# A change to a kernel

A Trainium2 kernel in raw Bass. Each change is traced through the code before it is run; then its result is given, and at the end why.

## The inputs

From the reference program:

~~~python
kernel_name = 'mk_seq_preln_d1_jaxref_r8_72a439'
_drawn_inputs = setup_inputs
def setup_inputs(seed: int=0):
    np.random.seed(seed)
    _w = jnp.asarray
    def _L0_attn_setup():
        import jax, jax.numpy as jnp
        import numpy as np
        B, N, D = (4, 512, 128)
        H, F = (16, 128)
        HD = D // H
        key = jax.random.key(seed)
        k1, k2, k3, k4, k5 = jax.random.split(key, 5)
        x = jax.random.normal(k1, (B, N, D), dtype=jnp.float32)
        W_qkv = jax.random.normal(k2, (3 * D, D), dtype=jnp.float32) * np.sqrt(2.0 / D)
        proj = jax.random.normal(k3, (H, HD, F), dtype=jnp.float32) / np.sqrt(HD)
        W_out = jax.random.normal(k4, (D, D), dtype=jnp.float32) * np.sqrt(2.0 / D)
        b_out = jnp.zeros((D,), dtype=jnp.float32)
        return {'x': x, 'W_qkv': W_qkv, 'proj': proj, 'W_out': W_out, 'b_out': b_out}
    _L0_attn_in = _L0_attn_setup()
    def _L0_ffn_setup():
        import jax, jax.numpy as jnp
        import numpy as np
        EMBED_DIM = 128
        HIDDEN_DIM = 512
        NUM_EXPERTS = 8
        TOP_K = 2
        key = jax.random.key(seed)
        ks = jax.random.split(key, 4)
        std1 = float(np.sqrt(2.0 / EMBED_DIM))
        std2 = float(np.sqrt(2.0 / HIDDEN_DIM))
        x = jax.random.normal(ks[0], (1, 256, EMBED_DIM), dtype=jnp.float32)
        w_router = jax.random.normal(ks[1], (EMBED_DIM, NUM_EXPERTS), dtype=jnp.float32) * 0.02
        w1 = jax.random.normal(ks[2], (NUM_EXPERTS, EMBED_DIM, HIDDEN_DIM), dtype=jnp.float32) * std1
        b1 = jnp.zeros((NUM_EXPERTS, HIDDEN_DIM), dtype=jnp.float32)
        w2 = jax.random.normal(ks[3], (NUM_EXPERTS, HIDDEN_DIM, EMBED_DIM), dtype=jnp.float32) * std2
        b2 = jnp.zeros((NUM_EXPERTS, EMBED_DIM), dtype=jnp.float32)
        return {'x': x, 'w_router': w_router, 'w1': w1, 'b1': b1, 'w2': w2, 'b2': b2}
    _L0_ffn_in = _L0_ffn_setup()
    _d = {'L0_attn_x': _L0_attn_in['x'], 'L0_attn_W_qkv': _L0_attn_in['W_qkv'], 'L0_attn_proj': _L0_attn_in['proj'], 'L0_attn_W_out': _L0_attn_in['W_out'], 'L0_attn_b_out': _L0_attn_in['b_out'], 'L0_ffn_w_router': _L0_ffn_in['w_router'], 'L0_ffn_w1': _L0_ffn_in['w1'], 'L0_ffn_b1': _L0_ffn_in['b1'], 'L0_ffn_w2': _L0_ffn_in['w2'], 'L0_ffn_b2': _L0_ffn_in['b2']}
    _x0 = _d['L0_attn_x']
    _d['L0_attn_x'] = jax.random.normal(jax.random.fold_in(jax.random.key(seed), 1), (8, 256, 128), dtype=_x0.dtype)
    del _x0
    return _d
def setup_inputs(seed=0):
    import zlib
    import numpy as np
    out = dict(_drawn_inputs(seed))
    spreads = {'L0_attn_b_out': (0.0, 0.1), 'L0_ffn_b1': (0.0, 0.377), 'L0_ffn_b2': (0.0, 0.378)}
    factors = {}
    for name, (base, spread) in spreads.items():
        noise = np.random.default_rng([zlib.crc32(name.encode()), seed]).standard_normal(out[name].shape)
        drawn = base * np.exp(spread * noise) if base else spread * noise
        out[name] = jnp.asarray(drawn.astype(out[name].dtype))
    for name, factor in factors.items():
        out[name] = (out[name] * factor).astype(out[name].dtype)
    return out
~~~

## The kernel

This version passes the check below. Parts that the changes do not touch are left out, as marked.

~~~python
import math
from contextlib import ExitStack
import concourse.bass as bass
from concourse import mybir
F32 = mybir.dt.float32
F32R = mybir.dt.float32r
BF16 = mybir.dt.bfloat16
U32 = mybir.dt.uint32
I32 = mybir.dt.int32
ALU = mybir.AluOpType
ACT = mybir.ActivationFunctionType
AX = mybir.AxisListType
P = 128
D = 128
B, N = 8, 256
T = B * N // P
TPB = N // P
H, HD, F = 16, 8, 128
G = 4
HG = H // G
KS = 97
U = 16
RING = 4
# ... lines 24 to 27 left out
E, HID = 8, 512
C = HID // P
# ... lines 30 to 32 left out
RT = 4
NR = T // RT
ROW = 130
# ... lines 36 to 41 stand in the diff
XS = 6
WS = 4
YS = 4
GS = 3
MS = 4
# ... lines 47 to 55 stand in the diff
            return ctx.enter_context(nc.sbuf_tensor(name, shape, dt))
        def ps(name, shape):
            return ctx.enter_context(nc.psum_tensor(name, shape, F32))
        def sem(name):
            return ctx.enter_context(nc.semaphore(name))
        ident_s = sb("ident_s", [P, P])
# ... lines 62 to 70 left out
        b2_s = sb("b2_s", [E, D])
        upper_s = sb("upper_s", [P, P])
        upper_b = sb("upper_b", [P, P], BF16)
        ones_b = sb("ones_b", [P, P], BF16)
        cv = sb("cv", [P, CV_COLS])
        dest_s = sb("dest_s", [P, 2, T], U32)
# ... lines 77 to 79 left out
        x_all = sb("x_all", [P, T, D])
# ... lines 81 to 85 left out
        v_all = sb("v_all", [P, T, D])
        v_z = sb("v_z", [P, 2, TPB, H, 2 * SLOT])
        stack = sb("stack", [P, 2, G, 2, N], F32R)
        exps = sb("exps", [P, RING, 512])
# ... lines 90 to 97 left out
        mv2 = sb("mv2", [P, TPB, 2])
        rstd2 = sb("rstd2", [P, TPB])
        xn2 = sb("xn2", [P, 2, 2, RT, ROW])
        xn2T = sb("xn2T", [D, 2, N])
        lmax = sb("lmax", [P, T])
        ls = sb("ls", [P, T, E])
        lexp = sb("lexp", [P, T, E])
        lsum = sb("lsum", [P, T])
# ... lines 106 to 110 left out
        mask = sb("mask", [P, T, E], BF16)
        run = sb("run", [P, NR, E], BF16)
        part = sb("part", [P, E])
        rank_s = sb("rank_s", [P, RT, E])
        prod = sb("prod", [P, RT, 2, E])
# ... lines 116 to 121 stand in the diff
        rowf = sb("rowf", [P, NB])
        rowi = sb("rowi", [P, NB], I32)
        ei = sb("ei", [P, NB], I32)
        tag = sb("tag", [P, MS, 2, 2])
        b1_blk = sb("b1_blk", [P, WS, C])
        endi = sb("endi", [P, E], I32)
        xn = feats[:, 0:2, :].rearrange("p k (j d) -> p k j d", d=D)
        proj_raw = feats[0:KS - 1, 4:8, :].rearrange("p a n -> p (a n)")
        xnT = exps[:, 0:2, :]
# ... lines 131 to 141 stand in the diff
        tag_u = tag[:].bitcast(U32)
        gate = of_spare(T * E).rearrange("p (t e) -> p t e", e=E)
        over = of_spare(E * E).rearrange("p (e j) -> p e j", e=E)
        past = of_spare(NB * E).rearrange("p (k e) -> p k e", e=E)
        pastn = of_spare(NB * E).rearrange("p (k e) -> p k e", e=E)
# ... lines 147 to 154 left out
        gel_lo = [lo_flat[:, 2 * GT * k:2 * GT * (k + 1)].rearrange("p (a n) -> p a n", n=GT) for k in range(GS)]
        x_hi = [hi_flat[:, 2 * GT * GS + BT * k:2 * GT * GS + BT * (k + 1)] for k in range(WS)]
# ... lines 157 to 163 stand in the diff
        def cvec_of(name):
            return cv[:, CV[name][0]:CV[name][1]]
        feat_ps = ps("feat_ps", [P, RING, 512])
        kv_ps = ps("kv_ps", [P, 512])
        at_ps = ps("at_ps", [P, 512])
        mix_ps = ps("mix_ps", [P, 512])
        x_ps = ps("x_ps", [P, 512])
        y_ps = [mix_ps[:].rearrange("p (j n) -> p j n", j=2), at_ps[:].rearrange("p (j n) -> p j n", j=2)]
# ... lines 172 to 177 stand in the diff
        projw_in = sem("projw_in")
# ... lines 179 to 205 left out
        atT_sb = sem("atT_sb")
# ... lines 207 to 214 left out
        y_back = [sem(f"y_back_{g}") for g in range(NG)]
# ... lines 216 to 222 left out
        l2_rstd = sem("l2_rstd")
        l2_xn = sem("l2_xn")
        xn2T_ps = sem("xn2T_ps")
        xn2T_sb = sem("xn2T_sb")
        logit_mm = sem("logit_mm")
        whi_done = sem("whi_done")
        wlo_done = sem("wlo_done")
# ... lines 230 to 236 left out
        rank_done = sem("rank_done")
        pos_done = sem("pos_done")
# ... lines 239 to 247 stand in the diff
        filled = sem("filled")
        gate_done = sem("gate_done")
        gateT_ps = sem("gateT_ps")
        gateT_sb = sem("gateT_sb")
        bias_mm = sem("bias_mm")
        bias_done = sem("bias_done")
        w1_in = [sem(f"w1_in_{s}") for s in range(WS)]
# ... lines 255 to 257 left out
        xlo_done = sem("xlo_done")
        hid_mm = sem("hid_mm")
        gelu_done = sem("gelu_done")
# ... lines 261 to 266 left out
        y_sent = [sem(f"y_sent_{s}") for s in range(YS)]
# ... lines 268 to 275 left out
        def _(sp):
# ... lines 277 to 308 left out
            for b in range(2, B):
# ... lines 310 to 312 left out
                stack_batch(b)
# ... lines 314 to 320 stand in the diff
                s = k % WS
                if k >= WS:
                    sp.wait_ge(hid_mm, C * (k - WS + 1))
                    sp.wait_ge(gelu_done, C * (k - WS + 1))
                e = sp.value_load(ei[0:1, k:k + 1], min_val=0, max_val=E - 1)
                sp.dma_start(w1_slot_f[s], w1_f[:, bass.ds(e, 1), :, :]).then_inc(w1_in[s], 16)
                sp.dma_start(b1_blk[:, s, :], b1_s[:, bass.ds(e, 1), :]).then_inc(w1_in[s], 16)
            def rows_of(k):
                s = k % XS
                if k >= XS:
                    sp.wait_ge(xT_mm, k - XS + 1)
                    sp.wait_ge(tag_done, k - XS + 1)
# ... lines 333 to 361 stand in the diff
                sp.dma_start(ov[:, g * per:(g + 1) * per, :], x_b[:, g * per:(g + 1) * per, :]).then_inc(stored, 16)
            sp.wait_ge(stored, 16 * NG)
        @block.gpsimd
        def _(pool):
# ... lines 366 to 389 left out
            def v_z_of(b):
                pool.wait_ge(v_done, b // 2 + 1)
                if b >= 2:
                    pool.wait_ge(feat_used, b * U - (2 * U - 8))
# ... lines 394 to 404 stand in the diff
                    pool.wait_ge(xn2T_ps, b - 3)
                    pool.wait_ge(xn2_twice, b - 3)
                    for c in range(2):
                        pool.wait_ge(sent[c], 16 * RT * (b // 2 - 1))
                for j in range(TPB):
# ... lines 410 to 417 stand in the diff
                                   ALU.subtract).then_inc(wlo_done, 1)
                pool.tensor_tensor(w2[:, e, :, 1, :], w_raw[:, e % 2, 1, :].rearrange("p (c d) -> p c d", d=D),
                                   w2[:, e, :, 0, :].bitcast(F32), ALU.subtract).then_inc(wlo_done, 1)
            def send(r, c):
                t0, t1 = tiles_of(r)
                pool.wait_ge(gates_done, r + 1)
                pool.wait_ge(pos_done, r + 1)
                pool.wait_ge(dest_set, 4 * (r + 1))
                if c:
                    pool.wait_ge(xn2_twice, 2 * (r + 1))
                else:
                    pool.wait_ge(l2_xn, t1)
                for t in range(t0, t1):
                    pool.indirect_dma_start(out=xg, out_offset=bass.IndirectOffsetOnAxis(posu[:, t, c:c + 1], 0),
                                            in_=xn2[:, r % 2, c, t - t0, :], in_offset=None, bounds_check=XG_ROWS - 1,
                                            oob_is_err=False).then_inc(sent[c], 16)
            v_z_of(0)
            for b in range(B):
                if b >= 2:
                    norm_of(b - 2)
                if b + 1 < B:
                    v_z_of(b + 1)
                if b == 0:
                    pool.wait_ge(consts_in, 16 * CONSTS)
                    pool.wait_ge(ln_xn, T)
# ... lines 443 to 454 stand in the diff
            for k in range(NB):
                s = k % YS
                pool.wait_ge(tag_done, k + 1)
                for j in range(2):
                    pool.wait_ge(yout_done, 2 * k + j + 1)
                    pool.indirect_dma_start(out=y2, out_offset=bass.IndirectOffsetOnAxis(tag_u[:, k % MS, j, 0:1], 0),
                                            in_=y_out[s][:, j, :], in_offset=None, bounds_check=2 * T * P - 1,
                                            oob_is_err=False).then_inc(y_sent[s], 16)
        @block.vector
        def _(dve):
# ... lines 465 to 470 left out
            def norm_of(c):
                dve.wait_ge(ln_rstd, c + 1)
                if c >= 2:
                    dve.wait_ge(xnT_ps, c - 1)
                for j in range(TC):
                    t = c * TC + j
                    dve.tensor_scalar(xn[:, c % 2, j, :], x_all[:, t, :], mv[:, t, 0:1], rstd[:, t:t + 1],
                                      ALU.subtract, ALU.mult).then_inc(ln_xn, 1)
            def lo_of(c):
                dve.wait_ge(hi_done, c + 1)
                cs = slice(c * TC * P, (c + 1) * TC * P)
                dve.tensor_tensor(qk_lo[:, :, cs], feat_ps[:, 2 * (c % 2):2 * (c % 2) + 2, :],
# ... lines 483 to 488 stand in the diff
            stats_of(1)
            norm_of(0)
# ... lines 491 to 529 left out
            def link(ins):
                nonlocal steps
                steps += 1
                ins.then_inc(route, 1)
            def linked():
                dve.wait_ge(route, steps)
            def over_experts(a, n):
                return a.rearrange("p (t o) -> p t o", o=1).to_broadcast((P, n, E))
# ... lines 538 to 552 left out
            def top_index_of(r):
                t0, t1 = tiles_of(r)
                dve.wait_ge(topped, r + 1)
                for t in range(t0, t1):
                    ins = dve.max_index(topi[:, t, :], top8[:, t, :], ls[:, t, :])
                link(ins)
            def topf_of(r):
                t0, t1 = tiles_of(r)
                linked()
                link(dve.tensor_copy(topf[:, t0:t1, :], topi[:, t0:t1, 0:2]))
# ... lines 563 to 606 left out
            def rsum_of(r):
                t0, t1 = tiles_of(r)
                linked()
                link(dve.reciprocal(lsum[:, t0:t1], lsum[:, t0:t1]))
            def gates_of(r):
                t0, t1 = tiles_of(r)
                linked()
                if r >= 2:
                    for c in range(2):
# ... lines 616 to 624 stand in the diff
                    if b * U + u >= FR:
# ... lines 626 to 641 left out
                    if b in (4, 6) and u in behind:
                        behind[u]((b - 4) // 2)
                    if b >= 1 and u == 15:
# ... lines 645 to 669 stand in the diff
            top_of(r)
            top_index_of(r)
            topf_of(r)
# ... lines 673 to 678 stand in the diff
            posu_of(r)
# ... lines 680 to 720 stand in the diff
                    dve.wait_ge(hid_mm, C * (k - WS + 1))
                dve.tensor_tensor(x_lo[k % WS], xT_ps[k % 2][:, 0:BT], x_hi[k % WS].bitcast(F32),
                                  ALU.subtract).then_inc(xlo_done, 1)
            def gel_hi_of(k):
                dve.wait_ge(gelu_done, C * k + 2)
# ... lines 726 to 761 left out
            y_of(NB - 2)
# ... lines 763 to 768 stand in the diff
                dve.tensor_tensor(x_g[:, g, :], y_in[:, g, 1, :], x_g[:, g, :], ALU.add).then_inc(res_done, 1)
        @block.scalar
        def _(act):
            def xnT_of(c):
# ... lines 773 to 775 left out
                act.copy(xnT[:, c % 2, :], xnT_bank(c)[:]).then_inc(xnT_sb, 1)
# ... lines 777 to 796 left out
            def atT_of(b):
                act.wait_ge(feat_used, b * U + U)
                act.copy(atT[:], at_ps[:]).then_inc(atT_sb, 1)
            def attnT_of(b):
                act.wait_ge(attnT_ps, b + 1)
                act.copy(attnT[:], at_ps[:, 0:N]).then_inc(attnT_sb, 1)
            def xn2T_of(b):
# ... lines 804 to 810 stand in the diff
                if b >= 4:
                    act.wait_ge(sent[1], 16 * RT * (b // 2 - 1))
                act.copy(xn2[:, k, 1, at:at + TPB, 0:D], xn2[:, k, 0, at:at + TPB, 0:D]).then_inc(xn2_twice, 1)
            def lexp_of(r):
                t0, t1 = tiles_of(r)
                act.wait_ge(shifted, r + 1)
                act.activation(lexp[:, t0:t1, :], ls[:, t0:t1, :], ACT.Exp).then_inc(lexp_done, 1)
                act.wait_ge(topped, r + 1)
                act.activation(etop[:, t0:t1, :], top8[:, t0:t1, 0:2], ACT.Exp).then_inc(lexp_done, 1)
            act.wait_ge(pool_set, 6)
            for b in range(B):
                k = b % 2
                for u in range(U):
# ... lines 824 to 826 left out
                    if b == 0 and u == 1:
# ... lines 828 to 836 stand in the diff
                        if u == 2:
                            act.copy(w1[:, b, 0, :], w_raw[:, k, 0, :]).then_inc(whi_done, 1)
# ... lines 839 to 841 left out
                    if u == 11:
                        act.wait_ge(feat_used, b * U + 8)
                        act.copy(kvT[:], kv_ps[:, 0:2 * F]).then_inc(kvT_sb, 1)
                    if b >= 1 and u == 12:
                        attnT_of(b - 1)
                    if u == 13:
                        act.wait_ge(kvz_ps, b + 1)
                        src = kv_ps[:, 2 * F:4 * F].rearrange("p (s h l c) -> p l s h c", s=2, h=HG, l=2)
                        dst = kv_z[:].rearrange("p (s l h) c -> p l s h c", s=2, l=2)
# ... lines 851 to 858 stand in the diff
            attnT_of(B - 1)
            xn2T_of(B - 1)
# ... lines 861 to 869 stand in the diff
                    act.wait_ge(hid_mm, C * (k - WS + 1))
                act.copy(x_hi[k % WS], xT_ps[k % 2][:, 0:BT]).then_inc(xhi_done, 1)
            def y_hi_of(k):
# ... lines 873 to 875 left out
                if k >= YS:
                    act.wait_ge(yout_done, 2 * (k - YS + 1))
# ... lines 878 to 882 left out
            for k in range(NB):
                if k >= GS:
                    act.wait_ge(glo_done, 2 * (k - GS + 1))
                for c in range(C):
                    act.wait_ge(hid_mm, C * k + 2 * (c // 2) + 2)
                    half = slice((c % 2) * BT, (c % 2 + 1) * BT)
                    act.activation(gel[k % GS][:, c // 2, half], feat_ps[:, 2 * (k % 2) + c // 2, half],
                                   ACT.Gelu_apprx_tanh, bias=b1_blk[:, k % WS, c:c + 1]).then_inc(gelu_done, 1)
                if k + 2 < NB:
                    x_hi_of(k + 2)
                act.wait_ge(gelu_done, C * k + C)
                if k >= GS:
                    act.wait_ge(down_mm, k - GS + 1)
                act.copy(gel_hi[k % GS][:, 1, :], gel[k % GS][:, 1, :]).then_inc(ghi_act, 1)
                if k >= 2:
# ... lines 898 to 908 stand in the diff
            for _ in range(WARM_UP):
                pe.matmul(mix_ps[:], atT[:, 0:P], atT[:], start=True, stop=True)
# ... lines 911 to 981 left out
            def attnT_of(b):
                pe.wait_ge(attn_done, b + 1)
                for j in range(TPB):
                    mm = pe.transpose(at_ps[:, j * P:(j + 1) * P], attn[:, j, :], ident_s[:])
                mm.then_inc(attnT_ps, 1)
            def y_of(b):
                pe.wait_ge(attnT_sb, b + 1)
                for j in range(TPB):
                    mm = pe.matmul(mix_ps[:, j * D:(j + 1) * D], attnT[:, j * P:(j + 1) * P], woT_s[:],
                                   start=True, stop=True)
# ... lines 992 to 1001 stand in the diff
                pe.wait_ge(xn2T_sb, b + 1)
                for j in range(TPB):
                    mm = pe.matmul(logit_ps[:, b * TPB + j, :], xn2T[:, b % 2, j * P:(j + 1) * P], wr_s[:],
                                   start=True, stop=True)
                mm.then_inc(logit_mm, 1)
# ... lines 1007 to 1018 left out
            for b in range(B):
# ... lines 1020 to 1022 left out
                for u in range(U):
# ... lines 1024 to 1031 left out
                        v_of(CH - 1)
                    if b == 0 and u < 4:
# ... lines 1034 to 1040 stand in the diff
                    if u == 4:
                        pe.wait_ge(vz_done, b * 2 + 2)
                    if 4 <= u < 12:
                        kv_round(k, u - 4)
                    if b >= 1 and u == 7:
# ... lines 1046 to 1060 stand in the diff
                        for s in range(2):
                            mm = pe.transpose(kv_ps[:, (2 + s) * F:(3 + s) * F], kvT[:, s * F:(s + 1) * F], ident_s[:])
                        mm.then_inc(kvz_ps, 1)
# ... lines 1064 to 1069 left out
                        attn_round(0)
# ... lines 1071 to 1104 stand in the diff
                if k >= 2:
                    pe.wait_ge(xlo_done, k - 1)
                for j in range(2):
                    mm = pe.transpose(xT_ps[k % 2][:, j * P:(j + 1) * P], xgs[:, s, j, 0:D], ident_s[:])
                mm.then_inc(xT_mm, 1)
            def up(k):
                pe.wait_ge(w1_in[k % WS], 32 * (k // WS + 1))
# ... lines 1112 to 1119 stand in the diff
                    dst = feat_ps[:, 2 * (k % 2) + c // 2, (c % 2) * BT:(c % 2 + 1) * BT]
                    pe.matmul(dst, w[:, 0, lhs], x_hi[k % WS], start=True, stop=False)
                    pe.matmul(dst, w[:, 0, lhs], x_lo[k % WS], start=False, stop=False)
# ... lines 1123 to 1128 stand in the diff
                if k >= 2:
                    pe.wait_ge(yout_done, 2 * (k - 1))
                for j in range(2):
                    for c in range(C):
                        at = slice((c % 2) * BT + j * P, (c % 2) * BT + (j + 1) * P)
# ... lines 1134 to 1140 left out
            for k in range(NB):
# ... lines 1142 to 1144 left out
                if k >= 2:
# ... lines 1146 to 1151 stand in the diff
    import numpy as np
# ... lines 1153 to 1158 left out
    w1 = np.asarray(L0_ffn_w1)
# ... lines 1160 to 1169 stand in the diff
        "proj3": proj3.reshape(96, H * F),
        "woT": np.asarray(L0_attn_W_out).T.reshape(2, 2, HG, HD, D).transpose(0, 2, 1, 3, 4).reshape(D, D),
        "bout": np.tile(np.asarray(L0_attn_b_out).reshape(1, D), (P, 1)),
# ... lines 1173 to 1185 left out
    y2 = nc.dram_tensor("y2", (2 * T * P, D), F32, kind="Internal").ap()
# ... lines 1187 to 1190 left out
~~~

## The check

Each version is built for the chip and then run in the instruction-level simulator with its race detector on. The run must end, and the outputs must be finite and agree with the reference within bounds. A version can fail by a data race, a semaphore race, a deadlock, NaN or inf, wrong values, a read of memory that it has not written, or a refusal by the build. The simulator fills memory that was never written with NaN and refuses most reads of bytes that still belong to an earlier tile.

## Change 1, to the kernel above

~~~diff
--- before.py
+++ after.py
@@ -36,6 +36,9 @@
 BT = 256
 CAP = T * P + BT
 NB = 23
+EARLY = 5
+ER = 3
+SURE = ER * RT
 TRASH = E * CAP
 XG_ROWS = TRASH + BT
 FAR = 1 << 20
@@ -47,9 +50,9 @@
 GT = 512
 TG = GT // P
 NG = T // TG
-CV = dict(expert=(0, E), base=(E, 2 * E), thr=(2 * E, 3 * E), one=(3 * E, 4 * E),
-          blk=(4 * E, 4 * E + NB), blkrow=(4 * E + NB, 4 * E + 2 * NB))
-CV_COLS = 4 * E + 2 * NB
+CV = dict(expert=(0, E), base=(E, 2 * E), thr=(2 * E, 3 * E), one=(3 * E, 4 * E), full=(4 * E, 5 * E),
+          following=(5 * E, 6 * E), blk=(6 * E, 6 * E + NB), blkrow=(6 * E + NB, 6 * E + 2 * NB))
+CV_COLS = 6 * E + 2 * NB
 def build(nc, x, wqkvT, proj3, woT, bout, wr, wcat, b1, b2, ident, upper, cvec, dest, xg, y2, out):
     with ExitStack() as ctx:
         def sb(name, shape, dt=F32):
@@ -116,6 +119,10 @@
         posf = sb("posf", [P, T, 2])
         posu = sb("posu", [P, T, 2], U32)
         nblk = sb("nblk", [P, E])
+        taken_upto = sb("taken_upto", [P, E + 1])
+        taken = sb("taken", [P, E + 1])
+        from_row = sb("from_row", [P, E])
+        first_row = sb("first_row", [P, 1])
         upto = sb("upto", [P, E])
         eblk = sb("eblk", [P, NB])
         first = sb("first", [P, NB])
@@ -131,11 +138,11 @@
         st_f = stack[:].bitcast(F32)
         w1_f = w1[:].bitcast(F32)
         spare = w_raw[:].rearrange("p a b n -> p (a b n)")
-        taken = [0]
+        given = [0]
         def of_spare(n):
-            taken[0] += n
-            assert taken[0] <= 4 * HID
-            return spare[:, taken[0] - n:taken[0]]
+            given[0] += n
+            assert given[0] <= 4 * HID
+            return spare[:, given[0] - n:given[0]]
         xgs = v_all[:].rearrange("p t d -> p (t d)")[:, 0:XS * 2 * ROW].rearrange("p (s j w) -> p s j w", s=XS, j=2)
         xgs_u = xgs.bitcast(U32)
         xn2_u = xn2[:].bitcast(U32)
@@ -157,7 +164,7 @@
         x_lo = [lo_flat[:, 2 * GT * GS + BT * k:2 * GT * GS + BT * (k + 1)] for k in range(WS)]
         y_sum = [exps[:, k, 0:BT].rearrange("p (j d) -> p j d", d=D) for k in range(YS)]
         y_out = [exps[:, k, BT:2 * BT].rearrange("p (j d) -> p j d", d=D) for k in range(YS)]
-        gate_T = exps[0:E]
+        gate_T = v_all[0:E].rearrange("e t d -> e (t d)").rearrange("e (g n) -> e g n", n=GT)
         y_in = feats[:].rearrange("p (g c) n -> p g c n", c=2)
         x_g = x_all[:].rearrange("p (g t) d -> p g (t d)", t=TG)
         x_b = x_all[:].rearrange("p (b j) d -> p b (j d)", j=TPB)
@@ -172,6 +179,7 @@
         logit_ps = x_ps[:, 0:T * E].rearrange("p (t e) -> p t e", e=E)
         xT_ps = [x_ps, kv_ps]
         rank_ps = x_ps[:, T * E:2 * T * E].rearrange("p (t e) -> p t e", e=E)
+        count_ps = [x_ps[:, 2 * T * E + E * i:2 * T * E + E * (i + 1)] for i in range(2)]
         consts_in = sem("consts_in")
         first_in = sem("first_in")
         ones_set = sem("ones_set")
@@ -239,9 +247,11 @@
         gates_done = sem("gates_done")
         run_done = sem("run_done")
         dest_set = sem("dest_set")
+        taken_set = sem("taken_set")
         xn2_twice = sem("xn2_twice")
         sent = [sem("sent_first"), sem("sent_second")]
         count_mm = sem("count_mm")
+        counted = sem("counted")
         list_done = sem("list_done")
         ends_done = sem("ends_done")
         fill_set = sem("fill_set")
@@ -314,7 +324,7 @@
                 sp.wait_ge(wlo_done, 2 * (b - 1))
                 sp.dma_start(w_raw[:, b % 2, :, :], wcat[b]).then_inc(w_in[b % 2], 16)
             sp.wait_ge(feat_mm, B * U)
-            sp.wait_ge(ends_done, 1)
+            sp.wait_ge(list_done, 2)
             sp.wait_ge(wlo_done, 2 * E)
             sp.wait_ge(vz_done, 2 * B)
             def w1_of(k):
@@ -333,29 +343,35 @@
                 row = sp.value_load(rowi[0:1, k:k + 1], min_val=0, max_val=TRASH)
                 sp.dma_start(xgs[:, s, :, :], xg[bass.ds(row, BT), :].rearrange("(j p) w -> p j w", p=P)
                              ).then_inc(xg_in[s], 16)
+            w1_of(0)
+            w1_of(1)
+            for c in range(2):
+                sp.wait_ge(sent[c], 16 * SURE)
+            rows_of(0)
+            rows_of(1)
+            w1_of(2)
+            rows_of(2)
+            w1_of(3)
+            rows_of(3)
+            rows_of(4)
+            sp.wait_ge(ends_done, 1)
             for e in range(E):
                 row = sp.value_load(endi[0:1, e:e + 1], min_val=0, max_val=TRASH)
                 sp.dma_start(xg[bass.ds(row, BT), :].rearrange("(p j) w -> p j w", j=2), fill[:]).then_inc(filled, 16)
-            sp.wait_ge(list_done, 2)
-            for k in range(2):
-                w1_of(k)
-            sp.wait_ge(sent[0], 16 * T)
-            sp.wait_ge(sent[1], 16 * T)
+            sp.wait_ge(list_done, 4)
+            w1_of(4)
+            for c in range(2):
+                sp.wait_ge(sent[c], 16 * T)
             sp.wait_ge(filled, 16 * (E + 1))
-            for k in range(2):
-                rows_of(k)
-            for k in range(2, WS):
-                w1_of(k)
-                rows_of(k)
-            for k in range(WS, NB):
+            for k in range(EARLY, NB):
                 rows_of(k)
                 w1_of(k)
             for s in range(YS):
                 sp.wait_ge(y_sent[s], 32 * ((NB - s + YS - 1) // YS))
-            yv = y2.rearrange("(c p t) d -> p c (t d)", c=2, p=P)
+            yv = y2.rearrange("(p g c t) d -> p g (c t d)", p=P, g=NG, c=2)
             ov = out.rearrange("(b p j) d -> p b (j d)", p=P, j=TPB)
-            for g in range(0, NG, 2):
-                sp.dma_start(y_in[:, g, :, :], yv[:, :, g * GT:(g + 1) * GT]).then_inc(y_back[g], 16)
+            for g in range(NG):
+                sp.dma_start(y_in[:, g, :, :].rearrange("p c n -> p (c n)"), yv[:, g, :]).then_inc(y_back[g], 16)
             for g in range(NG):
                 sp.wait_ge(res_done, g + 1)
                 per = TG // TPB
@@ -394,11 +410,20 @@
                 dst = v_z[:, b % 2, :, :, :].rearrange("p j (s l h) c -> p l (j s) h c", s=2, l=2)
                 for l in range(2):
                     pool.tensor_copy(dst[:, l, :, :, SLOT * l:SLOT * l + HD], v_src[:, b, l]).then_inc(vz_done, 1)
-            def norm_of(b):
+            def rstd2_of(b):
                 pool.wait_ge(l2_mv, 2 * b + 2)
                 pool.tensor_scalar(rstd2[:], mv2[:, :, 1], EPS, None, ALU.add).then_inc(l2_veps, 1)
                 pool.wait_ge(l2_veps, b + 1)
                 pool.tensor_tensor(rstd2[:], rstd2[:], half_neg[:, 0:TPB], ALU.pow).then_inc(l2_rstd, 1)
+            def dest_of(b):
+                k, at = b // 2 % 2, TPB * (b % 2)
+                if b >= 4:
+                    for c in range(2):
+                        pool.wait_ge(sent[c], 16 * RT * (b // 2 - 1))
+                for c in range(2):
+                    pool.tensor_copy(xn2_u[:, k, c, at:at + TPB, D], dest_s[:, c, b * TPB:(b + 1) * TPB]).then_inc(dest_set, 1)
+            def norm_of(b):
+                rstd2_of(b)
                 pool.wait_ge(l2_rstd, b + 1)
                 k, at = b // 2 % 2, TPB * (b % 2)
                 if b >= 4:
@@ -410,8 +435,7 @@
                     t = b * TPB + j
                     pool.tensor_scalar(xn2[:, k, 0, at + j, 0:D], x_all[:, t, :], mv2[:, j, 0:1], rstd2[:, j:j + 1],
                                        ALU.subtract, ALU.mult).then_inc(l2_xn, 1)
-                for c in range(2):
-                    pool.tensor_copy(xn2_u[:, k, c, at:at + TPB, D], dest_s[:, c, b * TPB:(b + 1) * TPB]).then_inc(dest_set, 1)
+                dest_of(b)
             def w_lo_of(e):
                 pool.wait_ge(whi_done, 2 * e + 2)
                 pool.tensor_tensor(w1[:, e, 1, :], w_raw[:, e % 2, 0, :], w1_f[:, e, 0, :],
@@ -443,12 +467,23 @@
                     pool.tensor_tensor(x_all[:], x_all[:],
                                        bout_s[:].rearrange("p (o d) -> p o d", o=1).to_broadcast((P, T, D)),
                                        ALU.add).then_inc(xb_done, 1)
-                if b >= 4:
-                    send((b - 4) // 2, b % 2)
-                w_lo_of(b)
-            norm_of(B - 2)
+                if b <= 4:
+                    w_lo_of(b)
+                if b == 5:
+                    send(0, 0)
+                    send(0, 1)
+                if b == 6:
+                    w_lo_of(5)
+                    w_lo_of(6)
+                if b == 7:
+                    w_lo_of(7)
+                    send(1, 0)
+                    send(1, 1)
+            rstd2_of(B - 2)
+            dest_of(B - 2)
             send(NR - 2, 0)
-            norm_of(B - 1)
+            rstd2_of(B - 1)
+            dest_of(B - 1)
             send(NR - 2, 1)
             send(NR - 1, 0)
             send(NR - 1, 1)
@@ -483,6 +518,8 @@
                                   qk_hi[:, :, cs].bitcast(F32), ALU.subtract).then_inc(lo_done, 1)
             dve.memset(atT[:], 0.0).then_inc(zeros_set, 1)
             dve.memset(ones_b[:], 1.0).then_inc(ones_done, 1)
+            dve.memset(taken_upto[:], 0.0)
+            dve.memset(taken[:], 0.0).then_inc(taken_set, 1)
             dve.wait_ge(x_in[0], 16)
             stats_of(0)
             dve.wait_ge(x_in[1], 16)
@@ -616,9 +653,71 @@
                         dve.wait_ge(sent[c], 16 * RT * (r - 1))
                 rs = lsum[:, t0:t1].rearrange("p (t o) -> p t o", o=1).to_broadcast((P, RT, 2))
                 dve.tensor_tensor(xn2[:, r % 2, :, :, D + 1].rearrange("p c t -> p t c"), etop[:, t0:t1, :], rs, ALU.mult).then_inc(gates_done, 1)
-            before = {11: lmax_of, 12: shift_of, 13: top_of, 14: top_index_of, 15: topf_of}
-            behind = {0: chosen_of, 1: mask_of, 2: run_of, 3: lsum_of, 4: rsum_of, 5: rank_of, 6: prod_of, 7: pos_of,
-                      8: posu_of, 9: gates_of}
+            def norm2_of(b):
+                dve.wait_ge(l2_rstd, b + 1)
+                k, at = b // 2 % 2, TPB * (b % 2)
+                dve.wait_ge(xn2T_ps, b - 3)
+                dve.wait_ge(xn2_twice, b - 3)
+                for c in range(2):
+                    dve.wait_ge(sent[c], 16 * RT * (b // 2 - 1))
+                for j in range(TPB):
+                    t = b * TPB + j
+                    dve.tensor_scalar(xn2[:, k, 0, at + j, 0:D], x_all[:, t, :], mv2[:, j, 0:1], rstd2[:, j:j + 1],
+                                      ALU.subtract, ALU.mult).then_inc(l2_xn, 1)
+            def blocks_of(full):
+                n = EARLY if full else NB - EARLY
+                at = 0 if full else EARLY
+                i = 0 if full else 1
+                dve.wait_ge(count_mm, i + 1)
+                cnt = count_ps[i]
+                over_e = cnt.rearrange("p (e o) -> p e o", o=1).to_broadcast((P, E, E))
+                steps_e = cvec_of("full" if full else "thr").rearrange("p (o j) -> p o j", o=1).to_broadcast((P, E, E))
+                dve.tensor_tensor(over, over_e, steps_e, ALU.is_ge if full else ALU.is_gt).then_inc(counted, 1)
+                if not full:
+                    dve.tensor_tensor(endi[:], cnt, cvec_of("base"), ALU.add).then_inc(ends_done, 1)
+                dve.wait_ge(counted, i + 1)
+                link(dve.tensor_reduce(nblk[:], over, AX.X, ALU.add))
+                linked()
+                if not full:
+                    dve.wait_ge(taken_set, 2)
+                    link(dve.tensor_tensor(nblk[:], nblk[:], taken[:, 0:E], ALU.subtract))
+                    linked()
+                link(dve.tensor_tensor_scan(upto[:], cvec_of("one"), nblk[:], 0.0, ALU.mult, ALU.add))
+                linked()
+                stop = upto[:].rearrange("p (o e) -> p o e", o=1).to_broadcast((P, n, E))
+                number = cvec_of("blk")[:, 0:n].rearrange("p (k o) -> p k o", o=1).to_broadcast((P, n, E))
+                link(dve.tensor_tensor(past[:, 0:n, :], stop, number, ALU.is_le))
+                if full:
+                    link(dve.scalar_tensor_tensor(out=from_row[:], in0=upto[:], scalar=-float(BT),
+                                                  in1=cvec_of("following"), op0=ALU.mult, op1=ALU.add))
+                else:
+                    link(dve.tensor_tensor(from_row[:], taken[:, 1:E + 1], upto[:], ALU.subtract))
+                    linked()
+                    link(dve.scalar_tensor_tensor(out=from_row[:], in0=from_row[:], scalar=float(BT),
+                                                  in1=cvec_of("following"), op0=ALU.mult, op1=ALU.add))
+                    link(dve.tensor_scalar(first_row[:], taken[:, 0:1], float(BT), None, ALU.mult))
+                linked()
+                link(dve.tensor_reduce(eblk[:, 0:n], past[:, 0:n, :], AX.X, ALU.add))
+                link(dve.tensor_tensor(pastn[:, 0:n, :], past[:, 0:n, :],
+                                       from_row[:].rearrange("p (o e) -> p o e", o=1).to_broadcast((P, n, E)), ALU.mult))
+                linked()
+                dve.tensor_scalar(ei[:, at:at + n], eblk[:, 0:n], float(E - 1), None, ALU.min).then_inc(list_done, 1)
+                link(dve.tensor_reduce(first[:, 0:n], pastn[:, 0:n, :], AX.X, ALU.max))
+                linked()
+                link(dve.scalar_tensor_tensor(out=rowf[:, 0:n], in0=first[:, 0:n],
+                                              scalar=0.0 if full else first_row[:, 0:1], in1=cvec_of("blkrow")[:, 0:n],
+                                              op0=ALU.max, op1=ALU.add))
+                linked()
+                dve.tensor_scalar(rowi[:, at:at + n], rowf[:, 0:n], float(TRASH), None, ALU.min).then_inc(list_done, 1)
+                if full:
+                    link(dve.tensor_scalar(taken_upto[:, 1:E + 1], upto[:], float(EARLY), None, ALU.min))
+                    linked()
+                    dve.wait_ge(taken_set, 1)
+                    dve.tensor_tensor(taken[:, 0:E], taken_upto[:, 1:E + 1], taken_upto[:, 0:E],
+                                      ALU.subtract).then_inc(taken_set, 1)
+            before = {13: lmax_of, 14: shift_of, 15: top_of}
+            behind = {0: top_index_of, 1: topf_of, 2: chosen_of, 3: mask_of, 4: run_of, 5: lsum_of, 6: rsum_of,
+                      9: rank_of, 10: prod_of, 11: pos_of, 12: posu_of, 13: gates_of}
             for b in range(B):
                 for u in range(U):
                     dve.wait_ge(exp_done, b * U + (u + 1))
@@ -645,25 +744,32 @@
                         if b == 1:
                             dve.wait_ge(xb_done, 1)
                         x1_of(b - 1)
+            r = NR - 2
+            top_index_of(r)
             l2_stats_of(B - 2)
+            topf_of(r)
             l2_mv_of(B - 2)
-            r = NR - 2
             chosen_of(r)
             mask_of(r)
             run_of(r)
             lsum_of(r)
             rsum_of(r)
             gates_of(r)
+            dve.wait_ge(count_mm, 1)
             rank_of(r)
             prod_of(r)
             pos_of(r)
             posu_of(r)
+            norm2_of(B - 2)
             den_of(B - 1)
             rden_of(B - 1)
             attn_of(B - 1)
+            dve.wait_ge(wlo_done, 2 * E)
+            blocks_of(True)
             x1_of(B - 1)
             l2_stats_of(B - 1)
             l2_mv_of(B - 1)
+            norm2_of(B - 1)
             r = NR - 1
             lmax_of(r)
             shift_of(r)
@@ -673,6 +779,7 @@
             chosen_of(r)
             mask_of(r)
             run_of(r)
+            dve.wait_ge(count_mm, 2)
             rank_of(r)
             prod_of(r)
             pos_of(r)
@@ -680,41 +787,10 @@
             lsum_of(r)
             rsum_of(r)
             gates_of(r)
-            dve.wait_ge(count_mm, 1)
-            dve.wait_ge(wlo_done, 2 * E)
-            cnt = mix_ps[:, 0:E]
-            thr = cvec_of("thr").rearrange("p (o j) -> p o j", o=1).to_broadcast((P, E, E))
-            link(dve.tensor_tensor(over, cnt.rearrange("p (e o) -> p e o", o=1).to_broadcast((P, E, E)), thr,
-                                   ALU.is_gt))
-            dve.tensor_tensor(endi[:], cnt, cvec_of("base"), ALU.add).then_inc(ends_done, 1)
+            blocks_of(False)
+            link(dve.tensor_tensor(gate, lexp[:], over_experts(lsum[:], T), ALU.mult))
             linked()
-            link(dve.tensor_reduce(nblk[:], over, AX.X, ALU.add))
-            linked()
-            link(dve.tensor_tensor_scan(upto[:], cvec_of("one"), nblk[:], 0.0, ALU.mult, ALU.add))
-            linked()
-            stop = upto[:].rearrange("p (o e) -> p o e", o=1).to_broadcast((P, NB, E))
-            number = cvec_of("blk").rearrange("p (k o) -> p k o", o=1).to_broadcast((P, NB, E))
-            link(dve.tensor_tensor(past, stop, number, ALU.is_le))
-            linked()
-            link(dve.tensor_reduce(eblk[:], past, AX.X, ALU.add))
-            link(dve.tensor_tensor(pastn, past, stop, ALU.mult))
-            linked()
-            dve.tensor_scalar(ei[:], eblk[:], float(E - 1), None, ALU.min).then_inc(list_done, 1)
-            link(dve.tensor_reduce(first[:], pastn, AX.X, ALU.max))
-            linked()
-            link(dve.scalar_tensor_tensor(out=rowf[:], in0=first[:], scalar=-float(BT), in1=cvec_of("blkrow"),
-                                          op0=ALU.mult, op1=ALU.add))
-            linked()
-            link(dve.scalar_tensor_tensor(out=rowf[:], in0=eblk[:], scalar=float(CAP), in1=rowf[:], op0=ALU.mult,
-                                          op1=ALU.add))
-            linked()
-            dve.tensor_scalar(rowi[:], rowf[:], float(TRASH), None, ALU.min).then_inc(list_done, 1)
-            link(dve.tensor_tensor(gate[:], lexp[:], over_experts(lsum[:], T), ALU.mult))
-            linked()
-            dve.tensor_tensor(gate[:], gate[:], mask[:], ALU.mult).then_inc(gate_done, 1)
-            for g in range(NG):
-                dve.wait_ge(bias_mm, g + 1)
-                dve.tensor_tensor(x_g[:, g, :], feat_ps[:, g, :], x_g[:, g, :], ALU.add).then_inc(bias_done, 1)
+            dve.tensor_tensor(gate, gate, mask[:], ALU.mult).then_inc(gate_done, 1)
             def x_lo_of(k):
                 dve.wait_ge(xhi_done, k + 1)
                 if k >= WS:
@@ -763,6 +839,10 @@
             tag_of(NB - 1)
             y_of(NB - 1)
             for g in range(NG):
+                dve.wait_ge(bias_mm, g + 1)
+                dve.tensor_tensor(x_g[:, g, :], feat_ps[:, g, :], x_g[:, g, :], ALU.add).then_inc(bias_done, 1)
+            for g in range(NG):
+                dve.wait_ge(bias_done, g + 1)
                 dve.wait_ge(y_back[g], 16)
                 dve.tensor_tensor(x_g[:, g, :], y_in[:, g, 0, :], x_g[:, g, :], ALU.add).then_inc(pair_done, 1)
                 dve.wait_ge(pair_done, g + 1)
@@ -804,7 +884,7 @@
                 act.wait_ge(xn2T_ps, b + 1)
                 if b >= 2:
                     act.wait_ge(logit_mm, b - 1)
-                act.copy(xn2T[:, b % 2, :], x_ps[:, N:2 * N]).then_inc(xn2T_sb, 1)
+                act.copy(xn2T[:, b % 2, :], at_ps[:, N:2 * N]).then_inc(xn2T_sb, 1)
             def xn2_twice_of(b):
                 k, at = b // 2 % 2, TPB * (b % 2)
                 act.wait_ge(l2_xn, 2 * b + 2)
@@ -828,9 +908,9 @@
                         v_of(CH - 1)
                     if b >= 1 and u == 5:
                         atT_of(b - 1)
-                    if b >= 2 and u == 8:
+                    if b >= 2 and u == (8 if b % 2 else 10):
                         xn2T_of(b - 2)
-                    if b >= 2 and u == 9:
+                    if b >= 2 and u == (9 if b % 2 else 14):
                         xn2_twice_of(b - 2)
                     if u in (2, 3):
                         act.wait_ge(w_in[k], (b // 2) * 16 + 16)
@@ -851,8 +931,9 @@
                         for l in range(2):
                             cp = act.copy(dst[:, l, :, :, SLOT * l:SLOT * l + SLOT], src[:, l])
                         cp.then_inc(kvz_sb, 1)
-                    if b in (3, 5, 7) and u == 15:
-                        lexp_of((b - 3) // 2)
+                    if b in (4, 6) and u == 3:
+                        lexp_of((b - 4) // 2)
+            lexp_of(NR - 2)
             atT_of(B - 1)
             xn2T_of(B - 2)
             xn2_twice_of(B - 2)
@@ -861,9 +942,6 @@
             xn2_twice_of(B - 1)
             lexp_of(NR - 1)
             act.activation(warm[:], half_neg[:, 0:1], ACT.Gelu_apprx_tanh)
-            for g in range(NG):
-                act.wait_ge(gateT_ps, g + 1)
-                act.copy(gate_T[:, g, :], (kv_ps, at_ps)[g % 2][0:E, :]).then_inc(gateT_sb, 1)
             def x_hi_of(k):
                 act.wait_ge(xT_mm, k + 1)
                 if k >= WS:
@@ -898,11 +976,10 @@
                     y_hi_of(k - 2)
             y_hi_of(NB - 2)
             y_hi_of(NB - 1)
-            for s in range(YS):
-                act.wait_ge(y_sent[s], 32 * ((NB - s + YS - 1) // YS))
-            yv = y2.rearrange("(c p t) d -> p c (t d)", c=2, p=P)
-            for g in range(1, NG, 2):
-                act.dma_start(y_in[:, g, :, :], yv[:, :, g * GT:(g + 1) * GT]).then_inc(y_back[g], 16)
+            act.wait_ge(tag_done, NB)
+            for g in range(NG):
+                act.wait_ge(gateT_ps, g + 1)
+                act.copy(gate_T[:, g, :], xT_ps[g % 2][0:E, :]).then_inc(gateT_sb, 1)
         @block.tensor
         def _(pe):
             pe.wait_ge(zeros_set, 1)
@@ -992,10 +1069,9 @@
                 mm.then_inc(y_mm, 1)
             def xn2T_of(b):
                 pe.wait_ge(l2_xn, b * 2 + 2)
-                if b:
-                    pe.wait_ge(xn2T_sb, b)
+                pe.wait_ge(atT_sb, b + 2 if b < B - 1 else B)
                 for j in range(TPB):
-                    mm = pe.transpose(x_ps[:, N + j * P:N + (j + 1) * P], xn2[:, b // 2 % 2, 0, TPB * (b % 2) + j, 0:D],
+                    mm = pe.transpose(at_ps[:, N + j * P:N + (j + 1) * P], xn2[:, b // 2 % 2, 0, TPB * (b % 2) + j, 0:D],
                                       ident_s[:])
                 mm.then_inc(xn2T_ps, 1)
             def logits_of(b):
@@ -1034,7 +1110,7 @@
                         keep_busy((2, 2, 1, 1)[u])
                     if b >= 1 and u in (2, 3, 4):
                         attn_round(u - 1)
-                    if b in (4, 6) and u == 3:
+                    if b in (4, 6) and u == 8:
                         if b == 4:
                             pe.wait_ge(ones_done, 2)
                         ranks_of((b - 4) // 2)
@@ -1046,15 +1122,17 @@
                         if b >= 2:
                             pe.wait_ge(x1_done, b - 1)
                         atok_of(b - 1)
-                    if b >= 2 and u == 8:
+                    if b >= 2 and u == (8 if b % 2 else 10):
+                        xn2T_of(b - 2)
+                    if b >= 2 and u == (12 if b % 2 else 14):
                         if b in (4, 6):
                             pe.wait_ge(rank_done, (b - 4) // 2 + 1)
-                        xn2T_of(b - 2)
-                    if b >= 2 and u == 10:
                         if b == 2:
                             pe.wait_ge(consts_in, 16 * CONSTS)
                         logits_of(b - 2)
                     if b >= 1 and u == 11:
+                        if b >= 2:
+                            pe.wait_ge(xn2T_sb, b - 1)
                         attnT_of(b - 1)
                     if u == 13:
                         pe.wait_ge(kvT_sb, b + 1)
@@ -1071,34 +1149,28 @@
             pe.wait_ge(feat_done, B * U)
             for g in (1, 2, 3):
                 attn_round(g)
+            def counts_of(r, i):
+                pe.wait_ge(run_done, r + 1)
+                pe.matmul(count_ps[i], ones_b[:], run[:, r, :], start=True, stop=True).then_inc(count_mm, 1)
             ranks_of(NR - 2)
+            counts_of(NR - 2, 0)
             pe.wait_ge(x1_done, B - 1)
             atok_of(B - 1)
+            xn2T_of(B - 2)
             pe.wait_ge(rank_done, NR - 1)
-            xn2T_of(B - 2)
+            pe.wait_ge(counted, 1)
             logits_of(B - 2)
+            pe.wait_ge(xn2T_sb, B - 1)
             attnT_of(B - 1)
             y_of(B - 1)
             xn2T_of(B - 1)
             logits_of(B - 1)
             ranks_of(NR - 1)
-            pe.wait_ge(run_done, NR)
+            counts_of(NR - 1, 1)
+            pe.wait_ge(rank_done, NR)
+            pe.wait_ge(counted, 2)
+            pe.wait_ge(ends_done, 1)
             pe.wait_ge(x1_done, B)
-            pe.matmul(mix_ps[:, 0:E], ones_b[:], run[:, NR - 1, :], start=True, stop=True).then_inc(count_mm, 1)
-            pe.wait_ge(gate_done, 1)
-            for g in range(NG):
-                if g >= 2:
-                    pe.wait_ge(gateT_sb, g - 1)
-                for t in range(TG):
-                    mm = pe.transpose((kv_ps, at_ps)[g % 2][0:E, t * P:(t + 1) * P], gate[:, g * TG + t, :], ident_s[:])
-                mm.then_inc(gateT_ps, 1)
-            for g in range(NG):
-                pe.wait_ge(gateT_sb, g + 1)
-                for t in range(TG):
-                    mm = pe.matmul(feat_ps[:, g, t * P:(t + 1) * P], gate_T[:, g, t * P:(t + 1) * P], b2_s[:],
-                                   start=True, stop=True)
-                mm.then_inc(bias_mm, 1)
-            pe.wait_ge(list_done, 2)
             def x_of(k):
                 s = k % XS
                 pe.wait_ge(xg_in[s], 16 * (k // XS + 1))
@@ -1112,8 +1184,6 @@
                 pe.wait_ge(xlo_done, k + 1)
                 if k >= 2:
                     pe.wait_ge(gelu_done, C * (k - 1))
-                else:
-                    pe.wait_ge(bias_done, 2 * k + 2)
                 w = w1_slot[k % WS]
                 for c in range(C):
                     lhs = slice(c * P, (c + 1) * P)
@@ -1123,6 +1193,7 @@
                     mm = pe.matmul(dst, w[:, 1, lhs], x_hi[k % WS], start=False, stop=True)
                     mm.then_inc(hid_mm, 1)
             def down(k):
+                pe.wait_ge(list_done, 2 if k < EARLY else 4)
                 e = pe.value_load(ei[0:1, k:k + 1], min_val=0, max_val=E - 1)
                 pe.wait_ge(ghi_dve, k + 1)
                 pe.wait_ge(glo_done, 2 * k + 2)
@@ -1146,6 +1217,21 @@
                     down(k - 2)
             down(NB - 2)
             down(NB - 1)
+            pe.wait_ge(gate_done, 1)
+            pe.wait_ge(xlo_done, NB)
+            for g in range(NG):
+                if g >= 2:
+                    pe.wait_ge(gateT_sb, g - 1)
+                for t in range(TG):
+                    mm = pe.transpose(xT_ps[g % 2][0:E, t * P:(t + 1) * P], gate[:, g * TG + t, :], ident_s[:])
+                mm.then_inc(gateT_ps, 1)
+            pe.wait_ge(gelu_done, C * NB)
+            for g in range(NG):
+                pe.wait_ge(gateT_sb, g + 1)
+                for t in range(TG):
+                    mm = pe.matmul(feat_ps[:, g, t * P:(t + 1) * P], gate_T[:, g, t * P:(t + 1) * P], b2_s[:],
+                                   start=True, stop=True)
+                mm.then_inc(bias_mm, 1)
 _OUT = (B, N, D)
 def kernel(L0_attn_x, L0_attn_W_qkv, L0_attn_proj, L0_attn_W_out, L0_attn_b_out, L0_ffn_w_router,
            L0_ffn_w1, L0_ffn_b1, L0_ffn_w2, L0_ffn_b2):
@@ -1160,10 +1246,11 @@
     w2 = np.asarray(L0_ffn_w2).reshape(E, C, P, D).transpose(0, 2, 1, 3).reshape(E, P, C * D)
     cvec = np.zeros((P, CV_COLS), np.float32)
     for name, row in (("expert", np.arange(E)), ("base", CAP * np.arange(E)), ("thr", BT * np.arange(E)),
-                      ("one", np.ones(E)), ("blk", np.arange(NB)), ("blkrow", BT * np.arange(NB))):
+                      ("one", np.ones(E)), ("full", BT * (np.arange(E) + 1)), ("following", CAP * (np.arange(E) + 1)), ("blk", np.arange(NB)), ("blkrow", BT * np.arange(NB))):
         cvec[:, CV[name][0]:CV[name][1]] = row
-    dest = (T * np.arange(P)[:, None, None] + np.arange(T)[None, None, :]
-            + T * P * np.arange(2)[None, :, None]).astype(np.uint32)
+    t = np.arange(T)
+    dest = (2 * T * np.arange(P)[:, None, None] + (t // TG * 2 * TG + t % TG)[None, None, :]
+            + TG * np.arange(2)[None, :, None]).astype(np.uint32)
     arrays = {
         "x": np.asarray(L0_attn_x).reshape(T * P, D),
         "wqkvT": np.asarray(L0_attn_W_qkv).T,
~~~

### Trace

1. Hunks in order.
- Constants EARLY=5, ER=3, SURE=12; `cvec` gains `full` and `following`.
- New SBUF `taken_upto`, `taken`, `from_row`, `first_row`; the Python list becomes `given`.
- `gate_T` moves from `exps` to `v_all`; `count_ps` is x_ps columns 256..272; new semaphores `taken_set`, `counted`.
- SP loads five blocks early after `sent[c] >= 16 * SURE`; y2 is read back per group, all by SP.
- Pool: `norm_of` is split, w_lo and sends are rescheduled, norms 6 and 7 go to DVE.
- DVE: `norm2_of`, `blocks_of` run twice, router steps shift, bias add moves to the end.
- ACT: xn2T read from at_ps, lexp and gate_T copies move.
- PE: xn2T into at_ps, counts twice, bias matmuls last.
- Host: `dest` remapped.

2. Are five full blocks certain after three rounds? There are 12*128*2 = 3072 assignments. The sum of floor(cnt/256) is at least (3072 - 8*255)/256 = 4.03, so at least 5. EARLY is sound.

3. Is the row arithmetic right? Early: `from_row` = 2304(e+1) - 256*upto[e], masked by `past`. The maximum is the last past expert, because one expert has at most 6 blocks (1536 < 2304). Adding 256k gives 2304e + 256(k - upto[e-1]). Late: `nblk` has `taken` subtracted, `first_row` covers expert 0, and taken[8] stays 0 from the memset. A late k past the end gives at least TRASH, then the min clamps it. Late count is 23-5 = 18. This agrees.

4. New buffers: `taken_upto[:, 0:1]` is written only by the memset. The `taken` memset behind it increments `taken_set`, which is waited on at 1 before the subtract. The late round waits for 2. Reads of `over`, `upto`, `from_row` and `first_row` follow `linked()` or `counted`. `count_ps` is the single PSUM input in its instructions. Legal.

5. Does x_ps collide? After the loop PE writes ranks(2) and then counts(2,0). DVE waits `count_mm` 1 before `rank_of`, so it does not read the bank under the second matmul. PE waits `rank_done` 3 and `counted` 1 before logits(6). The last round uses `count_mm` 2, then `rank_done` 4, `counted` 2 and `ends_done` 1 before x_of(0). In the loop, logits at u=14 of b=4 wait `rank_done` 1, made at DVE u=9. Closed.

6. at_ps now holds xn2T in columns 256..512. For b=2, xn2T_of(0) waits atT_sb 2, so batch 1's copy is over. At u=11 `pe.wait_ge(xn2T_sb, b - 1)` precedes attnT, so ACT does not read the bank under PE. In the tail xn2T_of(7) follows y_of(7), which waits attnT_sb 8; logits(7) waits xn2T_sb 8 before down(1) writes at_ps. Closed.

7. Does Pool's rescheduling hang? w_raw for b=7 needs wlo_done 12, so w_lo_of(5), now at Pool b=6. Its norm_of(4) waits sent 64; send(0) was issued at b=5 after gates from DVE b=4, u=13. w_lo_of(7) waits whi_done 16, from ACT at b=7. send(1) needs gates_done 2, from DVE b=6. norm2_of(6) waits l2_rstd 7 and sent 128, both obtainable. No cycle appears. SP's w1_of(4) waits for block 0's hidden products, whose rows and weights are already requested.

8. `l2_xn` now has two engines incrementing. DVE's first increments wait l2_rstd 7, which Pool issues after its twelve normalisations and a semaphore handshake. rstd2_of(7) waits l2_mv 16, which DVE makes after norm2_of(6). mv2 and rstd2 are not overwritten early.

9. Now `sent`. Each scatter adds 16. SP waits `sp.wait_ge(sent[c], 16 * SURE)`, that is 192 for rounds 0..2, while round 3 adds 64 more to the same semaphore. Is round 3 held until round 2 has landed? Pool's tail is: dest_of(6), which waits sent 128; send(2,0); dest_of(7), again 128; send(2,1); send(3,0); send(3,1). `send(3,c)` waits gates_done 4, pos_done 4, dest_set 16, and l2_xn 16 or xn2_twice 8. Behind those, gates_of(3) waits sent 16*4*2 = 128, norm2_of(7) 128, and ACT's twice(7) 128. None waits 192. So with 128 counted, the 64 of round 2 and the 64 of round 3 may be in flight together.

10. Does queue order save it? The Trainium skill's page on DMA says a transfer's +1s come from up to 16 engines that finish independently, and that two DMAs in flight sharing one semaphore can meet the earlier one's wait while it is incomplete. For example, 15 engines posting 13 give 195 while one engine has not reached tile 11. Then 192 is met although round 2 is not wholly in xg, and rows_of(0) may read rows not yet written.

11. Did the older thresholds have this? 64 and 128 are waited on by Pool itself before the next round is issued (norm_of(4) before send(1), dest_of(6) before send(2)). 256 is the total. 192 is the only intermediate level without such a gate. The later `16 * T` wait comes after rows 0..4 have been requested.

12. Remaining places. `dest` gives 32p + 8(t//4) + t%4 + 4c, matching `(p g c t)`. `gate_T` over `v_all` is written after tag_done NB and after PE's transposes of xgs. Bias uses feat_ps after gelu_done C*NB and xT banks after xlo_done NB. What w1_slot aliases is left out; the early loads do follow attn_of(7) through list_done 2, but this cannot be settled from the printed lines.

13. Weighing: arithmetic, PSUM banks and liveness close. The open fault is SP's wait at 192 on `sent`, which round 3's increments can help meet. A stale xg read would follow from it, but the semaphore ambiguity exists on the ordering alone and comes first. The forecast is a semaphore race. The remaining doubt is whether the detector orders scatters of one Pool queue.

Verdict before the run: it fails with a semaphore race (chance of passing: 30 in 100).

### Result

The version failed with a semaphore race.

~~~text
SemaphoreRace: Pool (I-1537) increments semaphore 175:sent_first from 192 to 208 and is not ordered after SP (I-249)'s wait for it >= 192, which can be met by Pool (I-1497) (incremented it to 144), Pool (I-1500) (incremented it to 160), Pool (I-1503) (incremented it to 176), Pool (I-1506) (incremented it to 192) and also by Pool (I-1500) (incremented it to 160), Pool (I-1503) (incremented it to 176), Pool (I-1506) (incremented it to 192) and this update: on hardware the wait may pass after either.
~~~

## Trying a fix

Steps 9 to 11 found it: SP (I-249) waits for `sent_first` at 192, and Pool (I-1537), `send(3, 0)`'s first scatter, raises it to 208. Pool must wait for 192 itself before round 3, for each `c`: `sent[1]` has the same gap.

~~~diff
--- before.py
+++ after.py
@@ -448,4 +448,6 @@
                 pool.wait_ge(pos_done, r + 1)
                 pool.wait_ge(dest_set, 4 * (r + 1))
+                if r == ER:
+                    pool.wait_ge(sent[c], 16 * SURE)
                 if c:
                     pool.wait_ge(xn2_twice, 2 * (r + 1))
~~~

Every round 3 increment now follows the twelve increments that SP's 192 counts, so none can stand in for a missing one, on either semaphore. Pool issued those scatters earlier and they need nothing further from it, so the wait adds no cycle. Levels 64 and 128 are already gated and 256 is the total. The remaining risk is a fault hidden behind this one, such as an early load into `w1_slot`, whose aliases are left out. Chance of passing: 80 in 100.

The patched version passed the check.

The run confirms that Pool's own wait before round 3 removes the race on both semaphores and that the program ends with right values; the patched version was not run on a chip. It cures the fault and keeps the early loads, but gives up the overlap of round 3's scatters with round 2's on the same semaphore; `send(3, 0)` may still overlap `send(2, 1)`. "Pool must wait for 192 itself" is too strong: a separate semaphore for round 3 would also keep its increments out of SP's count.

## Why change 1 failed

An increment that a wait does not count is safe when it is ordered after the wait, or after the increments that the wait counted. The message applies this rule, and the Trainium skill's DMA page gives the ground for it: two DMAs in flight on one semaphore can meet the earlier one's wait before its data has landed. Before the change, SP waited only for the total, `16 * T`. A chip could thus read unwritten `xg` rows in `rows_of(0)` (not run).

The trace in hindsight. The forecast was right. Step 9 decided it, and "None waits 192" holds for every printed gate of `send(3,c)`. Steps 10 and 11 gave the mechanism and why 64, 128 and 256 are safe. The recounts hold: 1032/256 gives 4.03, 15 times 13 is 195 (the sixteenth engine's own posts come on top), and 16 times 12 is 192. The result settles step 13's doubt: the detector does not take the one Pool queue as an order between these scatters' completions. Step 12 left the aliasing of `w1_slot` open on left-out lines; the patched version leaves the early `w1_of` calls as they are, and it passed in the simulator.

To carry over. When a change adds a wait for part of a semaphore's total, check that every later increment is ordered, directly or through other engines, after that wait or after the increments that it counts. Otherwise add a wait that gives this order, or give the later increments a semaphore of their own.
